# A change to a kernel

A Trainium2 kernel in raw Bass. Each change is traced through the code before it is run; then its result is given, and at the end why.

## The inputs

From the reference program:

~~~python
kernel_name = 'mk_hybrid_d1_jaxref_r8_58bbe9'
~~~

The reference program's inputs, by name, type and shape:

~~~text
L0_attn_a_x: float32 [16, 256, 128]
L0_attn_a_wq: float32 [16, 64, 128]
L0_attn_a_wk: float32 [16, 64, 128]
L0_attn_a_wv: float32 [16, 64, 128]
L0_attn_a_wo: float32 [128, 1024]
L0_attn_b_Wq: float32 [128, 128]
L0_attn_b_Wk: float32 [128, 128]
L0_attn_b_Wv: float32 [128, 128]
L0_attn_b_Wo: float32 [128, 128]
L0_attn_b_bo: float32 [128]
L0_ffn_slot_init: float32 [64, 128]
L0_ffn_w1: float32 [256, 64]
L0_ffn_b1: float32 [64]
L0_ffn_w2: float32 [64, 64]
L0_ffn_b2: float32 [64]
L0_ffn_tau: float32 [1]
L0_ffn_Wih: float32 [384, 128]
L0_ffn_Whh: float32 [384, 128]
L0_ffn_bih: float32 [384]
L0_ffn_bhh: float32 [384]
L0_ffn_wq: float32 [128, 32]
L0_ffn_bq: float32 [32]
L0_ffn_wk: float32 [128, 32]
L0_ffn_bk: float32 [32]
L0_ffn_wv: float32 [128, 128]
L0_ffn_bv: float32 [128]
L0_ffn_ln_g: float32 [128]
L0_ffn_ln_b: float32 [128]
L0_ffn_wvp: float32 [128, 128]
L0_ffn_bvp: float32 [128]
L0_ffn_wo: float32 [128, 128]
L0_ffn_bo: float32 [128]
~~~

## The kernel

This version passes the check below. Parts that the changes do not touch are left out, as marked.

~~~python
import concourse.bass as bass
from concourse import mybir
from contextlib import ExitStack
import numpy as np
F32 = mybir.dt.float32
F16 = mybir.dt.float16
BF16 = mybir.dt.bfloat16
ACT = mybir.ActivationFunctionType
ALU = mybir.AluOpType
X_AXIS = mybir.AxisListType.X
NB, SEQ, D = 16, 256, 128
NT = NB * SEQ // 128
QT = SEQ // 128
H = 16
EA = 64
EB = D // H
GA = H // 4
NS, TOPK, DQ, DH = 64, 8, D // 4, D // 2
EPS = 1e-5
V_UP = 32.0
CHUNKS = 2
CB = NB // CHUNKS
CT = CB * QT
PAIRS = CB // 2
MASKED = -1e30
TAKEN = -3e38
W = EA + 1
ROLLS = H // 2
class Chain:
    def __init__(self, eng, sem):
        self.eng, self.sem, self.count, self.looped = eng, sem, 0, 0
    def link(self, ins):
        self.count += 1
        ins.then_inc(self.sem, 1)
        self.eng.wait_ge(self.sem, self.looped + self.count)
    def enter(self, trip, per):
        self.looped, self.before, self.per = trip * per, self.count, per
    def leave(self, trips):
        assert self.count - self.before == self.per, (self.count - self.before, self.per)
        self.looped, self.count = 0, self.before + trips * self.per
def a_steps(first=False, last=False):
    steps = []
    for g in range(GA):
        prepare = not (last and g == GA - 1)
        begun = not (first and g == 0)
        def put(cond, *new):
            steps.extend((kind, g, n) for kind, n in new if cond)
# ... lines 48 to 69 left out
def b_steps(par, former=True, before=True, ahead=True, ahead2=True):
    one, two = ahead, ahead2
    steps = []
    def put(cond, *names):
        if cond:
            steps.extend((n[0], par, n[1]) if isinstance(n, tuple) else (n, par, 0) for n in names)
    put(True, "soft")
    put(two, "norm")
    put(one, "v", ("roll", 0), ("roll", 1))
    put(before, "yt")
    put(former, ("gather", 1), "normal")
    put(two, "apply")
# ... lines 82 to 85 left out
    put(True, "sumexp")
    put(one, ("roll", 4), ("dots", 0), ("roll", 5))
    put(before, "add")
    put(one, ("roll", 6), ("flip", 0))
    put(two, "xt")
    put(one, ("roll", 7), ("dots", 1))
    put(True, ("gather", 0))
    put(two, "qk")
    put(one, ("flip", 1))
    return steps
A_PROLOGUE = [("norm", 3, 0), ("apply", 3, 0), ("xt", 3, 0), ("qk", 3, 0), ("qk", 3, 1), ("lo", 3, 0),
              ("lo", 3, 1), ("masks", 3, 0), ("max", 3, 0), ("v", 3, 0), ("vlo", 3, 0), ("masks", 3, 1), ("max", 3, 1)]
A_EPILOGUE = [("turn", 0, 0), ("pv", 0, 0), ("pv", 0, 1), ("normal", 0, 0), ("turn", 1, 0), ("project", 1, 0)]
B_PROLOGUE = [("norm", 0, 0), ("apply", 0, 0), ("xt", 0, 0), ("qk", 0, 0), ("v", 1, 0)]
for m in range(ROLLS):
    B_PROLOGUE += [("roll", 1, m)] + ([("dots", 1, m // 4)] if m % 4 == 3 else [])
B_PROLOGUE += [("flip", 1, 0), ("flip", 1, 1), ("norm", 1, 0), ("apply", 1, 0), ("xt", 1, 0), ("qk", 1, 0)]
B_EPILOGUE = [("yt", 0, 0), ("project", 0, 0), ("gather", 0, 1), ("normal", 0, 0), ("ffn_stats", 0, 0), ("add", 0, 0),
              ("ffn_apply", 0, 0), ("yt", 1, 0), ("project", 1, 0), ("add", 1, 0)]
R_STEPS = ("qk", "v", "turn", "project", "xt", "yt")
def fills_of(steps):
    return [s for s in steps if s[0] in R_STEPS]
A_PLAN = [(A_PROLOGUE, -1, None), (a_steps(first=True), 0, None), (a_steps(), 1, NB - 2),
          (a_steps(last=True), NB - 1, None), (A_EPILOGUE, NB, None)]
B_PLAN = [(B_PROLOGUE, -1, None), (b_steps(0, former=False, before=False) + b_steps(1, before=False), 0, None),
# ... lines 111 to 113 left out
F_PLAN = [("stats", 1), ("hidden", 0), ("apply", 1), ("logits", 0), ("hidden", 1),
          ("logits", 1), ("top", 0), ("alpha", 0), ("read", 0), ("top", 1), ("slots", 0), ("inputs", 0), ("alpha", 1),
          ("read", 1), ("gates", 0), ("slots", 1), ("inputs", 1)]
LATER = ["gates", "candidate", "new", "qkv", "scores", "probs", "attend", "ynorm", "values", "out"]
# ... lines 118 to 120 left out
class Fill:
    def __init__(self, number, looped, former):
        self.bank, self.count, self.former = number % 2, number + 1 + looped, former
def run_plan(eng, plan, do, chain=None, per=0):
    number, history = 0, []
    for steps, index, trips in plan:
        mine = fills_of(steps)
        if trips:
            assert len(mine) % 2 == 0 and [f[0] for f in history[-2:]] == mine[-2:]
            with eng.Fori(0, trips) as i:
                if chain:
                    chain.enter(i, per)
                past, k = [(f, index - 1 + i) for f in mine[-2:]], 0
                for step in steps:
                    fill = None
                    if step[0] in R_STEPS:
                        fill = Fill(number + k, i * len(mine), past[-2])
                        past.append((step, index + i))
                        k += 1
                    do(step, index + i, fill)
            if chain:
                chain.leave(trips)
            history += [(f, index + trips - 1) for f in mine]
            number += trips * len(mine)
        else:
            for step in steps:
                fill = None
                if step[0] in R_STEPS:
                    fill = Fill(number, 0, history[-2] if len(history) >= 2 else None)
                    history.append((step, index))
                    number += 1
                do(step, index, fill)
PACK_NAMES = {
# ... lines 154 to 160 left out
def build(nc, x_in, w_in, shapes, scratch, out):
    ctx = ExitStack()
    with ctx:
        def sb(name, shape, dt=F32, stage=ctx):
            return stage.enter_context(nc.sbuf_tensor(name, shape, dt))
        def sem(name):
            return ctx.enter_context(nc.semaphore(name))
# ... lines 168 to 177 left out
                    **dict(zip("ab", shape[1:-1])))
                column += size
        ident, identb = w["ident"], w["identb"]
        ones = sb("ones", [128, 128])
        a_wqk_h, a_wqk_l = sb("a_wqk_h", [128, 8, 2, 128], F16), sb("a_wqk_l", [128, 8, 2, 128], F16)
        a_wv_h, a_wv_l = sb("a_wv_h", [128, H * EA], F16), sb("a_wv_l", [128, H * EA], F16)
        b_w_h, b_w_l = sb("b_w_h", [128, 3, 128], F16), sb("b_w_l", [128, 3, 128], F16)
# ... lines 185 to 192 left out
        X = sb("X", [128, NT, D])
        stats, mv = sb("stats", [128, NT, 6]), sb("mv", [128, NT, 2])
        veps, rstd = sb("veps", [128, NT]), sb("rstd", [128, NT])
        zeros, minus_m, shift = sb("zeros", [128, QT]), sb("minus_m", [128, QT]), sb("shift", [128, QT])
# ... lines 197 to 203 left out
        with ExitStack() as in_f:
# ... lines 205 to 208 left out
            CHUNK_BUFFERS = {
# ... lines 210 to 230 left out
        b_qt = sb("b_qt", [128, 2, SEQ])
        b_kh, b_kl = sb("b_kh", [128, 2, SEQ], F16), sb("b_kl", [128, 2, SEQ], F16)
        b_prod = sb("b_prod", [128, ROLLS, 2, SEQ])
        b_st = sb("b_st", [128, 2, 2 * SEQ])
        b_v = sb("b_v", [128, 2, QT, EB, 2 * H])
        b_e = sb("b_e", [128, 2, QT, H, H])
        b_m, b_rs = sb("b_m", [128, QT, H]), sb("b_rs", [128, 2, QT, H])
        b_w8 = sb("b_w8", [128, QT, H, EB, H])
        b_s = sb("b_s", [128, 2, QT, H * EB])
        b_o = sb("b_o", [128, QT, H, EB])
        b_y, b_yt = sb("b_y", [128, 2, QT, D]), sb("b_yt", [128, SEQ])
        banks = ctx.enter_context(nc.psum_tensor("PS", [128, 8, 512], F32))
        PS = [banks[:, i, :] for i in range(8)]
        R, T, M, O = PS[0:2], PS[2:4], PS[4:6], PS[6:8]
        TT, MM, OO = banks[:, 2:4, :], banks[:, 4:6, :], banks[:, 6:8, :]
# ... lines 246 to 250 left out
        set_mm, set_ev, consts_set = sem("set_mm"), sem("set_ev"), sem("consts_set")
        def mm3(pe, dst, ah, al, bh, bl, start, stop):
            pe.matmul(dst, ah, bh, start=start, stop=False, skip_group_check=True)
            pe.matmul(dst, ah, bl, start=False, stop=False, skip_group_check=True)
            return pe.matmul(dst, al, bh, start=False, stop=stop, skip_group_check=True)
        def wait(eng, semaphore, value):
            if not (isinstance(value, int) and value <= 0):
                eng.wait_ge(semaphore, value)
        def one_tile(t):
            return slice(t, t + 1) if isinstance(t, int) else bass.ds(t, 1)
        def norm_stats(dve, link, X, tile, n, o=0):
            for t in range(n):
                ins = dve.bn_stats(stats[:, o + t, :], X[:, one_tile(tile + t), :].rearrange("p a d -> p (a d)"))
            link(ins)
            dve.memset(gate[:, :], 0.0)
            for t in range(n):
                ins = dve.bn_aggr(mv[:, o + t, :], stats[:, o + t, :])
            return ins
        def norm_rstd(pool, link, n, o=0):
            link(pool.tensor_tensor(veps[:, o:o + n], mv[:, o:o + n, 1], eps[:, 0:n], ALU.add))
            return pool.tensor_tensor(rstd[:, o:o + n], veps[:, o:o + n], minus_half[:, 0:n], ALU.pow)
        def norm_apply(dve, X, tile, n, dst, o=0):
            for t in range(n):
                ins = dve.tensor_scalar(dst[:, t, 0:D], X[:, one_tile(tile + t), :].rearrange("p a d -> p (a d)"),
                                        mv[:, o + t, 0:1], rstd[:, o + t:o + t + 1], ALU.subtract, ALU.mult)
            return ins
# ... lines 277 to 281 left out
        def early_norm(dve, link, kind, rep):
            k = rep * CHUNKS + 1
            if kind == "ffn_stats":
                norm_stats(dve, link, X, 0, CT, CT).then_inc(f["stats"], 1)
            else:
                dve.wait_ge(f["rstd"], k)
                norm_apply(dve, X, 0, CT, f_xs[0], CT).then_inc(f["normed"], 1)
        def early_rstd(pool, link, rep):
            pool.wait_ge(f["stats"], rep * CHUNKS + 1)
            norm_rstd(pool, link, CT, CT).then_inc(f["rstd"], 1)
# ... lines 292 to 298 left out
        def a_read(step, b):
            kind, g, j = step
            u = GA * b + g
            return {"qk": (a_lo, 2 * (u + 1) + j + 1), "v": (a_values, u + 2),
                    "turn": (a_turned, u - 1), "project": (a_added, b), "xt": (a_xl, b + 2)}[kind]
        def half(par):
            return slice(64 * par, 64 * par + 64)
# ... lines 306 to 415 left out
            def do(step, b, fill):
                kind, g, j = step
                u = GA * b + g
                me, nx = g % 2, (g + 1) % 2
                if kind in ("xt", "qk", "v", "turn"):
                    act.wait_ge(a_filled, fill.count)
                    src = R[fill.bank]
                if kind == "xt":
                    act.activation(xh[:, :], src[:, 0:SEQ], ACT.Copy).then_inc(a_xh, 1)
                elif kind == "qk":
                    act.activation(a_qk_h[:, nx, j, :, :].rearrange("p z t -> p (z t)"), src[:, :],
                                   ACT.Copy).then_inc(a_hi, 1)
                elif kind == "v":
                    act.activation(a_vh[:, (g + 1) % GA, :, :, 0:EA], src[:, :].rearrange("p (t h e) -> p t h e", t=QT, h=4),
                                   ACT.Copy).then_inc(a_vhi, 1)
                elif kind == "exps":
                    act.wait_ge(a_exp_mm, 2 * u + j + 1)
                    act.activation((a_p0, a_p1)[j][:, me, :, :, :].rearrange("p a h q -> p a (h q)"),
                                   TT[:, :, 0:512 - 256 * j], ACT.Exp, scale=EA ** -0.5)
                elif kind == "exph":
                    act.activation((a_ph0, a_ph1)[j][:, me, :, :, :].rearrange("p a h q -> p a (h q)"),
                                   TT[:, :, 0:512 - 256 * j], ACT.Exp, scale=EA ** -0.5).then_inc(a_exped, 1)
                elif kind == "turn":
                    c = 2 * ((g - 2) % GA)
                    act.activation(a_ot[:, c:c + 2, :], src[:, :].rearrange("p (c t) -> p c t", c=2),
                                   ACT.Copy).then_inc(a_turned, 1)
            run_plan(act, A_PLAN, do)
        def a_vector(dve, chain):
            link, split = chain.link, {}
            def do(step, b, fill):
                kind, g, j = step
                u = GA * b + g
                me, nx = g % 2, (g + 1) % 2
                if kind in ("ffn_stats", "ffn_apply"):
                    early_norm(dve, link, kind, 0)
                elif kind == "norm":
                    if isinstance(b, int) and b == 0:
                        dve.wait_ge(x_late, 16)
                    norm_stats(dve, link, X, (b + 1) * QT, QT).then_inc(a_stats, 1)
                elif kind == "apply":
                    dve.wait_ge(a_rstd, b + 2)
                    norm_apply(dve, X, (b + 1) * QT, QT, xn).then_inc(a_normed, 1)
                elif kind == "xt":
                    dve.wait_ge(a_xh, b + 2)
                    dve.tensor_tensor(xl[:, :], R[fill.bank][:, 0:SEQ], xh[:, :], ALU.subtract).then_inc(a_xl, 1)
                elif kind == "qk":
                    split[j] = fill.bank
                elif kind == "lo":
                    dve.wait_ge(a_hi, 2 * (u + 1) + j + 1)
                    dve.tensor_tensor(a_qk_l[:, nx, j, :, :].rearrange("p z t -> p (z t)"), R[split[j]][:, :],
                                      a_qk_h[:, nx, j, :, :].rearrange("p z t -> p (z t)"),
                                      ALU.subtract).then_inc(a_lo, 1)
                elif kind == "v":
                    split[2] = fill.bank
                elif kind == "vlo":
                    dve.wait_ge(a_vhi, u + 2)
                    dve.tensor_tensor(a_vl[:, (g + 1) % GA, :, :, :], R[split[2]][:, :].rearrange("p (t h e) -> p t h e", t=QT, h=4),
                                      a_vh[:, (g + 1) % GA, :, :, 0:EA], ALU.subtract).then_inc(a_values, 1)
                elif kind == "max":
                    dve.wait_ge(a_max_mm, 2 * (u + 1) + j + 1)
                    dve.tensor_reduce(a_nm[:, nx, j, :].rearrange("p (a h) -> p a h", a=2)[:, :, 0:2],
                                      MM[:, :, 0:256 * (j + 1)].rearrange("p a (h k) -> p a h k", h=2),
                                      X_AXIS, ALU.max, negate=True).then_inc(a_maxed, 1)
                elif kind == "maxrow":
                    dve.wait_ge(a_row_mm, u + 1)
                    dve.tensor_copy(a_nmt[:, me, :], a_row[:, 0:SEQ]).then_inc(a_maxrow, 1)
                elif kind == "normal":
                    dve.wait_ge(a_pv, 2 * u)
                    o = OO[:, :, 0:4 * W].rearrange("p q (h e) -> p q h e", h=4)
                    link(dve.reciprocal(a_rs[:, :, :], o[:, :, :, EA:EA + 1].rearrange("p q h a -> p q (h a)")))
                    dve.tensor_tensor(a_o[:, nx, :, :, :], o[:, :, :, 0:EA],
                                      a_rs[:, :, :].unsqueeze(3).to_broadcast([128, QT, 4, EA]),
                                      ALU.mult).then_inc(a_normal, 1)
                elif kind == "project":
                    dve.wait_ge(a_filled, fill.count)
                    xb = X[:, bass.ds((b - 1) * QT, QT), :]
                    dve.tensor_tensor(xb, R[fill.bank][:, 0:SEQ].rearrange("p (t d) -> p t d", t=QT), xb,
                                      ALU.add).then_inc(a_added, 1)
            run_plan(dve, A_PLAN, do, chain, 1 + GA)
            dve.wait_ge(a_added, NB)
        def a_gpsimd(pool, chain):
            def do(step, b, fill):
                kind, g, j = step
                u = GA * b + g
                if kind == "ffn_stats":
                    early_rstd(pool, chain.link, 0)
                elif kind == "norm":
                    pool.wait_ge(a_stats, b + 2)
                    norm_rstd(pool, chain.link, QT).then_inc(a_rstd, 1)
                elif kind == "exph":
                    pool.wait_ge(a_exped, 2 * u + j + 1)
                    p, ph, pl = ((a_p0, a_ph0, a_pl0), (a_p1, a_ph1, a_pl1))[j]
                    pool.tensor_tensor(*(n[:, g % 2, :, :, :].rearrange("p a h q -> p (a h q)") for n in (pl, p, ph)),
                                       ALU.subtract).then_inc(a_split, 1)
            run_plan(pool, A_PLAN, do, chain, 1)
        b_filled = sem("b_filled")
        b_stats, b_rstd, b_normed = sem("b_stats"), sem("b_rstd"), sem("b_normed")
        b_xh, b_xl, b_hi, b_lo, b_values = sem("b_xh"), sem("b_xl"), sem("b_hi"), sem("b_lo"), sem("b_values")
        b_rolled, b_multiplied, b_dotted = sem("b_rolled"), sem("b_multiplied"), sem("b_dotted")
        b_shifted, b_exped, b_weighed, b_normal = sem("b_shifted"), sem("b_exped"), sem("b_weighed"), sem("b_normal")
        b_raised, b_flipped = sem("b_raised"), sem("b_flipped")
        b_gathered, b_summed, b_divided = sem("b_gathered"), sem("b_summed"), sem("b_divided")
        b_stored, b_loaded, b_turned, b_added = sem("b_stored"), sem("b_loaded"), sem("b_turned"), sem("b_added")
        def rolled_values(par, t, h0, n):
            v = b_v[:, par, t, 0:1, h0:h0 + 1]
            return bass.AP(v.tensor, v.offset, [list(v.ap[0]), [1, n], [2 * H, EB], [1, H]])
        def rolled_exps(par, t, h0, n):
            x = b_e[:, par, t, h0:h0 + 1, 0:1]
            return bass.AP(x.tensor, x.offset, [list(x.ap[0]), [H, n], [0, EB], [1, H]])
        def b_read(step, i):
            kind, par, j = step
            b = 2 * i + par
            return {"qk": (b_lo, b + 3), "v": (b_values, b + 2), "yt": (b_turned, b - 1), "project": (b_added, b - 1),
                    "xt": (b_xl, b + 3)}[kind]
        def b_tensor(pe):
            def do(step, i, fill):
# ... lines 532 to 534 left out
                if fill:
                    dst = R[fill.bank]
                    if fill.former:
                        wait(pe, *b_read(*fill.former))
                if kind == "xt":
                    pe.wait_ge(b_normed, b + 3)
                    for t in range(QT):
                        ins = pe.transpose(dst[:, t * 128:(t + 1) * 128], xn[:, t, :], ident[:, :])
                    ins.then_inc(b_filled, 1)
                elif kind == "qk":
                    pe.wait_ge(b_xl, b + 3)
                    for z in range(2):
                        ins = mm3(pe, dst[:, z * SEQ:(z + 1) * SEQ], b_w_h[:, z, :], b_w_l[:, z, :],
                                  xh[:, :], xl[:, :], z == 0, z == 1)
                    ins.then_inc(b_filled, 1)
                elif kind == "v":
                    for t in range(QT):
                        tok = slice(t * 128, t * 128 + 128)
                        ins = mm3(pe, dst[:, t * 128:(t + 1) * 128], xh[:, tok], xl[:, tok],
                                  b_w_h[:, 2, :], b_w_l[:, 2, :], t == 0, t == 1)
                    ins.then_inc(b_filled, 1)
                elif kind == "roll":
                    m = ROLLS * (b + 1) + j
                    if j == 0:
                        pe.wait_ge(b_lo, b + 2)
                    wait(pe, b_multiplied, m - 1)
                    for e in range(2):
                        pe.matmul(T[j % 2][:, e * SEQ:(e + 1) * SEQ], w["roll"][:, 2 * j + e, :], b_kh[:, nx, :],
# ... lines 563 to 566 left out
                elif kind == "dots":
                    pe.wait_ge(b_multiplied, ROLLS * (b + 1) + 4 * j + 4)
                    wait(pe, b_raised, 2 * b + j + 1)
                    for n in range(4):
                        ins = pe.matmul(M[j][32 * n:32 * n + 32, :], w["heads"][:, :],
                                        b_prod[:, 4 * j + n, :, :].rearrange("p e t -> p (e t)"), start=True, stop=True)
                    ins.then_inc(b_dotted, 1)
                elif kind == "flip":
                    pe.wait_ge(b_raised, 2 * (b + 1) + j + 1)
                    if j == 0:
                        wait(pe, b_shifted, b)
                    for t in range(QT):
                        for e in range(2):
                            ins = pe.matmul(O[nx][:, t * 256 + 128 * j:t * 256 + 128 * j + 128]
                                            .rearrange("p (n e h) -> p n e h", n=4, e=2)[:, :, e, :],
                                            b_st[:, j, e * SEQ + t * 128:e * SEQ + t * 128 + 128],
                                            ident[:, :].rearrange("p (n h) -> p n h", n=4)[:, :, 0:H],
                                            start=True, stop=True)
                    ins.then_inc(b_flipped, 1)
                elif kind == "yt":
                    pe.wait_ge(b_loaded, 16 * (b - 1))
                    for t in range(QT):
                        ins = pe.transpose(dst[:, t * 128:(t + 1) * 128], b_y[:, par, t, :], ident[:, :])
                    ins.then_inc(b_filled, 1)
                elif kind == "project":
                    pe.wait_ge(b_turned, b - 1)
                    for t in range(QT):
                        out_t = dst[:, t * 128:(t + 1) * 128]
                        pe.matmul(out_t, b_yt[:, t * 128:(t + 1) * 128], w["b_wo"][:, :], start=True, stop=False)
                        ins = pe.matmul(out_t, ones[0:1, :], w["b_bo"][:, :], start=False, stop=True)
                    ins.then_inc(b_filled, 1)
            run_plan(pe, B_PLAN, do)
        def b_scalar(act):
            def do(step, i, fill):
                kind, par, j = step
                b = 2 * i + par
                if kind in ("xt", "qk", "v", "yt"):
                    act.wait_ge(b_filled, fill.count)
                    src = R[fill.bank]
                if kind == "xt":
                    act.activation(xh[:, :], src[:, 0:SEQ], ACT.Copy).then_inc(b_xh, 1)
                elif kind == "qk":
                    act.activation(b_qt[:, par, :], src[:, 0:SEQ], ACT.Copy)
                    act.activation(b_kh[:, par, :], src[:, SEQ:2 * SEQ], ACT.Copy).then_inc(b_hi, 1)
                elif kind == "apply":
                    act.wait_ge(b_rstd, b + 3)
                    for t in range(QT):
                        ins = act.activation(xn[:, t, :], X[:, one_tile((b + 2) * QT + t), :].rearrange("p a d -> p (a d)"),
                                             ACT.Identity, scale=rstd[:, t:t + 1], bias=shift[:, t:t + 1])
                    ins.then_inc(b_normed, 1)
                elif kind == "v":
                    wait(act, b_weighed, 2 * b)
                    for n in range(2):
                        ins = act.activation(b_v[:, 1 - par, :, :, n * H:(n + 1) * H],
                                             src[:, 0:SEQ].rearrange("p (t h e) -> p t e h", t=QT, h=H), ACT.Copy)
                    ins.then_inc(b_values, 1)
                elif kind == "dots":
                    act.wait_ge(b_dotted, 2 * (b + 1) + j + 1)
                    act.activation(b_st[:, j, :], M[j][:, :], ACT.Copy).then_inc(b_raised, 1)
                elif kind == "soft":
                    act.wait_ge(b_shifted, b + 1)
                    act.activation(b_e[:, par, :, :, :], b_e[:, par, :, :, :], ACT.Exp, scale=EB ** -0.5).then_inc(b_exped, 1)
                elif kind == "yt":
                    act.activation(b_yt[:, :], src[:, 0:SEQ], ACT.Copy).then_inc(b_turned, 1)
            run_plan(act, B_PLAN, do)
        def b_vector(dve, chain):
            link, bank = chain.link, [None]
            def do(step, i, fill):
                kind, par, j = step
                b = 2 * i + par
                if kind in ("ffn_stats", "ffn_apply"):
                    early_norm(dve, link, kind, 1)
                elif kind == "norm":
                    norm_stats(dve, link, X, (b + 2) * QT, QT).then_inc(b_stats, 1)
                elif kind == "xt":
                    dve.wait_ge(b_xh, b + 3)
                    dve.tensor_tensor(xl[:, :], R[fill.bank][:, 0:SEQ], xh[:, :], ALU.subtract).then_inc(b_xl, 1)
                elif kind == "qk":
                    dve.wait_ge(b_hi, b + 3)
                    dve.tensor_tensor(b_kl[:, par, :], R[fill.bank][:, SEQ:2 * SEQ], b_kh[:, par, :],
                                      ALU.subtract).then_inc(b_lo, 1)
                elif kind == "roll":
                    dve.wait_ge(b_rolled, ROLLS * (b + 1) + j + 1)
                    if j % 4 == 0:
                        wait(dve, b_dotted, 2 * b + j // 4 + 1)
                    dve.tensor_tensor(b_prod[:, j, :, :], T[j % 2][:, :].rearrange("p (e t) -> p e t", e=2),
                                      b_qt[:, 1 - par, :].unsqueeze(1).to_broadcast([128, 2, SEQ]),
                                      ALU.mult).then_inc(b_multiplied, 1)
                elif kind == "soft":
                    dve.wait_ge(b_flipped, 2 * (b + 1))
                    sc = O[par][:, :].rearrange("p (t s h) -> p t h s", t=QT, s=H)
                    link(dve.tensor_reduce(b_m[:, :, :], sc, X_AXIS, ALU.max))
                    dve.tensor_tensor(b_e[:, par, :, :, :], sc, b_m[:, :, :].unsqueeze(3).to_broadcast([128, QT, H, H]),
                                      ALU.subtract).then_inc(b_shifted, 1)
                elif kind == "sumexp":
                    dve.wait_ge(b_exped, b + 1)
                    link(dve.tensor_reduce(b_rs[:, par, :, :], b_e[:, par, :, :, :],
                                           X_AXIS, ALU.add))
                    dve.reciprocal(b_rs[:, par, :, :].rearrange("p t h -> p (t h)"),
                                   b_rs[:, par, :, :].rearrange("p t h -> p (t h)")).then_inc(b_divided, 1)
                elif kind == "gather":
                    dve.wait_ge(b_weighed, 2 * b if j else 2 * b + 1)
                    ins = dve.tensor_reduce(b_s[:, par ^ j, j, :], b_w8[:, j, :, :, :].rearrange("p h e s -> p (h e) s"),
                                            X_AXIS, ALU.add)
                    ins.then_inc((b_gathered, b_summed)[j], 1)
                elif kind == "project":
                    bank[0] = R[fill.bank], fill.count
                elif kind == "add":
                    projected, count = bank[0]
                    dve.wait_ge(b_filled, count)
                    xb = X[:, bass.ds((b - 2) * QT, QT), :]
                    ins = dve.tensor_tensor(xb, projected[:, 0:SEQ].rearrange("p (t d) -> p t d", t=QT), xb, ALU.add)
                    ins.then_inc(b_added, 1)
            run_plan(dve, B_PLAN, do, chain, 2 * 3)
            dve.wait_ge(b_added, NB)
        def b_gpsimd(pool, chain):
            def do(step, i, fill):
                kind, par, j = step
                b = 2 * i + par
                if kind == "ffn_stats":
                    early_rstd(pool, chain.link, 1)
                elif kind == "norm":
                    pool.wait_ge(b_stats, b + 3)
                    pool.tensor_tensor(minus_m[:, :], zeros[:, :], mv[:, 0:QT, 0], ALU.subtract)
                    chain.link(norm_rstd(pool, chain.link, QT))
                    pool.tensor_tensor(shift[:, :], minus_m[:, :], rstd[:, 0:QT], ALU.mult).then_inc(b_rstd, 1)
                elif kind == "normal":
                    pool.wait_ge(b_summed, b)
                    pool.wait_ge(b_divided, b)
                    wait(pool, b_stored, 32 * (b - 1))
                    pool.tensor_tensor(b_o[:, :, :, :].rearrange("p t h e -> p (t h) e"),
                                       b_s[:, 1 - par, :, :].rearrange("p t (h e) -> p (t h) e", e=EB),
                                       b_rs[:, 1 - par, :, :].rearrange("p t h -> p (t h)").unsqueeze(2)
                                       .to_broadcast([128, QT * H, EB]), ALU.mult).then_inc(b_normal, 1)
                elif kind == "weigh":
                    if j == 0:
                        pool.wait_ge(b_exped, b + 1)
                        pool.wait_ge(b_values, b + 1)
                        wait(pool, b_gathered, b)
                    else:
                        wait(pool, b_summed, b)
                    pool.tensor_tensor(b_w8[:, j, :, :, :], rolled_values(par, j, 0, H), rolled_exps(par, j, 0, H),
                                       ALU.mult).then_inc(b_weighed, 1)
            run_plan(pool, B_PLAN, do, chain, 2 * 2)
        GROUPS = CT // 4
        def f_order(t):
            b, q = divmod(t, QT)
            return (b // 2) * 4 + q * 2 + b % 2
        def f_plan(do, rep):
            for kind, c in F_PLAN:
                do(kind, c, c + rep * CHUNKS + 1)
        def f_banks(c):
            return PS[4 * c:4 * c + 4], (PS[6:8], PS[4:6])[c]
        def f_tensor(pe, rep):
            def do(kind, c, k):
                v = chunk[c]
                B, L = f_banks(c)
# ... lines 724 to 817 left out
            def router(pe, c, k, n):
                pe.wait_ge(f["xt_ev"], (k - 1) * GROUPS + n + 1)
                wait(pe, f["gelu"], (k - 1) * GROUPS + n - 1 if (c or n >= 2) else 0)
                pe.matmul(PS[2 + n % 2][0:DH, :], w["w1a"][:, :], f_xt[:, n * 512:(n + 1) * 512],
                          start=True, stop=True).then_inc(f["h_mm"], 1)
            f_plan(do, rep)
        def f_scalar(act, rep):
            def do(kind, c, k):
                v = chunk[c]
                B = f_banks(c)[0]
                if kind == "hidden":
                    for n in range(GROUPS + 1):
                        if n < GROUPS:
                            act.wait_ge(f["xt_mm"], (k - 1) * GROUPS + n + 1)
                            act.activation(f_xt[:, n * 512:(n + 1) * 512], PS[n % 2][:, :], ACT.Copy).then_inc(f["xt_ev"], 1)
                        if n == 0 and c:
                            act.wait_ge(f["logit_mm"], k - 1)
                        if n >= 1:
                            act.wait_ge(f["h_mm"], (k - 1) * GROUPS + n)
                            act.activation(f_h[0:DH, (n - 1) * 512:n * 512], PS[2 + (n - 1) % 2][0:DH, :], ACT.Gelu,
                                           bias=c1[:, :]).then_inc(f["gelu"], 1)
                elif kind == "alpha":
                    act.wait_ge(f["shifted"], k)
                    act.activation(f_e[:, :, :], f_e[:, :, :], ACT.Exp).then_inc(f["logit_exp"], 1)
                elif kind == "read":
                    act.wait_ge(f["alt_mm"], k)
                    for n in range(2):
                        ins = act.activation(v["alt"][:, 4 * n:4 * n + 4, :].rearrange("p a s -> p (a s)"), B[2 + n][:, :],
                                             ACT.Copy)
                    ins.then_inc(f["alt_ev"], 1)
                elif kind == "inputs":
                    act.wait_ge(f["sit_mm"], k)
                    act.activation(v["sit"][:, :], B[0][:, :], ACT.Copy).then_inc(f["sit"], 1)
                elif kind == "gates":
                    act.wait_ge(f["gates"], k)
                    act.activation(v["r"][:, :], v["r"][:, :], ACT.Tanh, scale=0.5)
                    act.activation(v["zg"][:, :], v["zg"][:, :], ACT.Tanh, scale=0.5).then_inc(f["gates_tanh"], 1)
                elif kind == "candidate":
                    act.wait_ge(f["n_in"], k)
                    act.activation(v["n"][:, :], v["n"][:, :], ACT.Tanh, bias=w["bih"][:, 2:3]).then_inc(f["n_tanh"], 1)
                elif kind == "qkv":
                    act.wait_ge(f["qk_mm"], k)
                    act.activation(v["q"][:, :], B[0][0:DQ, :], ACT.Identity, bias=w["bqk"][0:DQ, :]).then_inc(f["q"], 1)
                elif kind == "scores":
                    act.wait_ge(f["score"], k)
                    act.activation(v["s"][:, :, :], v["s"][:, :, :], ACT.Exp, scale=DQ ** -0.5).then_inc(f["score_exp"], 1)
                elif kind == "probs":
                    act.wait_ge(f["pt_mm"], k)
                    act.activation(v["pt"][:, :], B[0][:, :], ACT.Copy).then_inc(f["pt"], 1)
                elif kind == "ynorm":
                    act.wait_ge(f["yt_mm"], k)
                    act.activation(v["yt"][:, :], B[2][:, :], ACT.Copy).then_inc(f["yt"], 1)
            f_plan(do, rep)
        def f_vector(dve, rep, chain):
            link = chain.link
            def pairs(ap):
                return ap.rearrange("p (a d) -> p a d", a=PAIRS)
            def slots(ap):
                return ap.rearrange("p (b s) -> p b s", s=NS)
            def do(kind, c, k):
                v = chunk[c]
                B, L = f_banks(c)
# ... lines 880 to 978 left out
                elif kind == "out":
                    for n in range(4):
# ... lines 981 to 984 left out
                        dve.tensor_tensor(xs, B[n][:, :].rearrange("p (a e) -> p a e", a=2), xs,
                                          ALU.add).then_inc(f["added"], 1)
            f_plan(do, rep)
            dve.wait_ge(f["added"], (rep + 1) * CHUNKS * 4)
        def f_gpsimd(pool, rep, chain):
            def do(kind, c, k):
                if kind == "stats":
                    pool.wait_ge(f["stats"], k)
                    norm_rstd(pool, chain.link, CT).then_inc(f["rstd"], 1)
                elif kind == "attend":
                    pool.wait_ge(f["ystats"], k)
                    norm_rstd(pool, chain.link, PAIRS, c * CT).then_inc(f["yrstd"], 1)
            f_plan(do, rep)
        def set_tensor(pe):
# ... lines 999 to 1008 left out
            pe.matmul(PS[5][:, 0:128], cmid_rows[:, :], w["wo"], start=True, stop=False)
            pe.matmul(PS[5][:, 0:128], ones[0:1, :], w["bo"], start=False, stop=True).then_inc(set_mm, 1)
            pe.wait_ge(consts_set, 1)
        def set_vector(dve, link):
# ... lines 1013 to 1020 left out
            dve.tensor_copy(bv_rows[:, :], PS[3][:, 0:128])
            dve.tensor_scalar(wcomb[:, :], PS[7][:, 0:128], w["ln_g"], None, ALU.mult).then_inc(set_ev, 1)
            link(dve.scalar_tensor_tensor(inv_tau[:, 0:1], w["tau"], -1.0, w["tau"], ALU.mult, ALU.max))
            link(dve.tensor_scalar(inv_tau[:, 0:1], inv_tau[:, 0:1], 0.1, None, ALU.add))
            link(dve.reciprocal(inv_tau[:, 1:2], inv_tau[:, 0:1]))
            dve.tensor_scalar(w2s[:, :], w["w2b"], inv_tau[:, 1:2], None, ALU.mult)
            link(dve.tensor_copy(b_w_h[:, :, :], w["b_wqkv"]))
            dve.tensor_tensor(b_w_l[:, :, :], w["b_wqkv"], b_w_h[:, :, :], ALU.subtract)
            dve.wait_ge(set_mm, 2)
            dve.tensor_tensor(c1[:, :], PS[4][0:DH, 0:1], w["b1"], ALU.add)
            dve.tensor_copy(crow[:, :], PS[5][:, 0:128]).then_inc(consts_set, 1)
        block = ctx.enter_context(nc.Block())
        @block.sync
        def _(sp):
            early = 2 * QT
            sp.dma_start(X[:, 0:early, :], x_in[:, 0:early, :]).then_inc(x_early, 16)
            for n in ("first", "masks"):
                sp.dma_start(packs[n][:, :], w_in[n]).then_inc(a_loaded, 16)
            sp.dma_start(X[:, early:NT, :], x_in[:, early:NT, :]).then_inc(x_late, 16)
            for n in ("rest", "rolls"):
                sp.dma_start(packs[n][:, :], w_in[n]).then_inc(w_loaded, 16)
            for b in range(NB):
                slot = scratch[b % 2]
                sp.wait_ge(b_normal, b + 1)
                if b >= 2:
                    sp.wait_ge(b_loaded, 16 * (b - 1))
# ... lines 1047 to 1050 left out
                if b >= 2:
                    sp.wait_ge(b_turned, b - 1)
                sp.dma_start(b_y[:, b % 2, :, :], slot.rearrange("(t g) s e -> t (g s e)", t=QT)
                             .rearrange("t (p d) -> p t d", d=D)).then_inc(b_loaded, 16)
# ... lines 1055 to 1077 left out
        def _(act):
            act.wait_ge(dve_set, 1)
            a_scalar(act)
            act.wait_ge(consts_set, 1)
            f_scalar(act, 0)
            b_scalar(act)
            f_scalar(act, 1)
# ... lines 1085 to 1103 left out
        def _(pe):
            pe.wait_ge(pool_set, 1)
            pe.wait_ge(dve_set, 1)
            a_tensor(pe)
            set_tensor(pe)
            f_tensor(pe, 0)
            b_tensor(pe)
            f_tensor(pe, 1)
# ... lines 1112 to 1115 left out
    roll = np.zeros((128, H, 128), np.float16)
# ... lines 1117 to 1129 left out
def kernel(**inputs):
    import concourse.bacc as bacc
    from concourse.bass_utils import run_bass_kernel_spmd
    def get(name):
        return np.asarray(inputs[name])
    def ffn(name):
        return get("L0_ffn_" + name)
    def column(v):
        return v.reshape(-1, 1)
    def flat_t(v):
        return v.reshape(H * EA, D).T
# ... lines 1141 to 1165 left out
    x_in = nc.dram_tensor("x_dram", list(x.shape), F32, kind="ExternalInput").ap()
    w_in = {}
    for pack, names in PACK_NAMES.items():
# ... lines 1169 to 1175 left out
        w_in[pack] = nc.dram_tensor(pack + "_dram", list(a.shape), mybir.dt.from_np(a.dtype), kind="ExternalInput").ap()
    out = nc.dram_tensor("out_dram", list(x.shape), F32, kind="ExternalOutput").ap()
    scratch = nc.dram_tensor("scratch_dram", [2, H, SEQ, EB], F32, kind="Internal").ap()
# ... lines 1179 to 1182 left out
~~~

## The check

Each version is built for the chip and then run in the instruction-level simulator with its race detector on. The run must end, and the outputs must be finite and agree with the reference within bounds. A version can fail by a data race, a semaphore race, a deadlock, NaN or inf, wrong values, a read of memory that it has not written, or a refusal by the build. The simulator fills memory that was never written with NaN and refuses most reads of bytes that still belong to an earlier tile. The race detector takes semaphore waits and drains, with what follows from them, as order. Queue order serves between TensorE's matmuls and transposes, except in the row-tile case below; on another engine it does not order a compute instruction's write after an earlier compute instruction's read, whatever the distance. It also counts as data races, when nothing orders them, two engines on one PSUM bank and 32-partition quadrant, reads included; two matmuls from different row tiles of one tiling mode into one bank and quadrant; and two Pool instructions in which different Q7 cores both read or both write the same 16 partitions, the cores being counted from each operand's start partition. A wait on an engine's compute instruction covers its earlier compute instructions. Most reads of SBUF or PSUM bytes last written under another tensor's name are refused, padding included.

## Change 1, to the kernel above

~~~diff
--- before.py
+++ after.py
@@ -73,9 +73,11 @@
     def put(cond, *names):
         if cond:
             steps.extend((n[0], par, n[1]) if isinstance(n, tuple) else (n, par, 0) for n in names)
+    put(one, "v", "early")
     put(True, "soft")
     put(two, "norm")
-    put(one, "v", ("roll", 0), ("roll", 1))
+    put(True, "shift")
+    put(one, ("roll", 0), ("roll", 1))
     put(before, "yt")
     put(former, ("gather", 1), "normal")
     put(two, "apply")
@@ -86,9 +88,9 @@
     put(True, "sumexp")
     put(one, ("roll", 4), ("dots", 0), ("roll", 5))
     put(before, "add")
-    put(one, ("roll", 6), ("flip", 0))
+    put(one, ("roll", 6), ("flip", 0), ("roll", 7))
     put(two, "xt")
-    put(one, ("roll", 7), ("dots", 1))
+    put(one, ("dots", 1))
     put(True, ("gather", 0))
     put(two, "qk")
     put(one, ("flip", 1))
@@ -96,7 +98,7 @@
 A_PROLOGUE = [("norm", 3, 0), ("apply", 3, 0), ("xt", 3, 0), ("qk", 3, 0), ("qk", 3, 1), ("lo", 3, 0),
               ("lo", 3, 1), ("masks", 3, 0), ("max", 3, 0), ("v", 3, 0), ("vlo", 3, 0), ("masks", 3, 1), ("max", 3, 1)]
 A_EPILOGUE = [("turn", 0, 0), ("pv", 0, 0), ("pv", 0, 1), ("normal", 0, 0), ("turn", 1, 0), ("project", 1, 0)]
-B_PROLOGUE = [("norm", 0, 0), ("apply", 0, 0), ("xt", 0, 0), ("qk", 0, 0), ("v", 1, 0)]
+B_PROLOGUE = [("norm", 0, 0), ("apply", 0, 0), ("xt", 0, 0), ("qk", 0, 0), ("v", 1, 0), ("early", 1, 0)]
 for m in range(ROLLS):
     B_PROLOGUE += [("roll", 1, m)] + ([("dots", 1, m // 4)] if m % 4 == 3 else [])
 B_PROLOGUE += [("flip", 1, 0), ("flip", 1, 1), ("norm", 1, 0), ("apply", 1, 0), ("xt", 1, 0), ("qk", 1, 0)]
@@ -234,7 +236,8 @@
         b_st = sb("b_st", [128, 2, 2 * SEQ])
         b_v = sb("b_v", [128, 2, QT, EB, 2 * H])
         b_e = sb("b_e", [128, 2, QT, H, H])
-        b_m, b_rs = sb("b_m", [128, QT, H]), sb("b_rs", [128, 2, QT, H])
+        b_nm, b_rs = sb("b_nm", [128, QT, H], BF16), sb("b_rs", [128, 2, QT, H])
+        b_bo_h, b_bo_l, ones_h = sb("b_bo_h", [1, D], F16), sb("b_bo_l", [1, D], F16), sb("ones_h", [1, 128], F16)
         b_w8 = sb("b_w8", [128, QT, H, EB, H])
         b_s = sb("b_s", [128, 2, QT, H * EB])
         b_o = sb("b_o", [128, QT, H, EB])
@@ -510,9 +513,10 @@
             run_plan(pool, A_PLAN, do, chain, 1)
         b_filled = sem("b_filled")
         b_stats, b_rstd, b_normed = sem("b_stats"), sem("b_rstd"), sem("b_normed")
+        b_q = sem("b_q")
         b_xh, b_xl, b_hi, b_lo, b_values = sem("b_xh"), sem("b_xl"), sem("b_hi"), sem("b_lo"), sem("b_values")
         b_rolled, b_multiplied, b_dotted = sem("b_rolled"), sem("b_multiplied"), sem("b_dotted")
-        b_shifted, b_exped, b_weighed, b_normal = sem("b_shifted"), sem("b_exped"), sem("b_weighed"), sem("b_normal")
+        b_maxed, b_shifted, b_exped, b_weighed, b_normal = sem("b_maxed"), sem("b_shifted"), sem("b_exped"), sem("b_weighed"), sem("b_normal")
         b_raised, b_flipped = sem("b_raised"), sem("b_flipped")
         b_gathered, b_summed, b_divided = sem("b_gathered"), sem("b_summed"), sem("b_divided")
         b_stored, b_loaded, b_turned, b_added = sem("b_stored"), sem("b_loaded"), sem("b_turned"), sem("b_added")
@@ -525,7 +529,7 @@
         def b_read(step, i):
             kind, par, j = step
             b = 2 * i + par
-            return {"qk": (b_lo, b + 3), "v": (b_values, b + 2), "yt": (b_turned, b - 1), "project": (b_added, b - 1),
+            return {"qk": (b_q, b + 3), "v": (b_values, b + 2), "yt": (b_turned, b - 1), "project": (b_added, b - 1),
                     "xt": (b_xl, b + 3)}[kind]
         def b_tensor(pe):
             def do(step, i, fill):
@@ -553,7 +557,12 @@
                         ins = mm3(pe, dst[:, t * 128:(t + 1) * 128], xh[:, tok], xl[:, tok],
                                   b_w_h[:, 2, :], b_w_l[:, 2, :], t == 0, t == 1)
                     ins.then_inc(b_filled, 1)
-                elif kind == "roll":
+                elif kind == "shift":
+                    pe.wait_ge(b_maxed, b + 1)
+                    pe.matmul(O[par][:, :].rearrange("p (t s h) -> p t s h", t=QT, s=H), identb[:, :],
+                              b_nm[:, :, :].unsqueeze(2).to_broadcast([128, QT, H, H]), start=False, stop=True,
+                              skip_group_check=True).then_inc(b_shifted, 1)
+                elif kind == "early" or kind == "roll" and j > 0:
                     m = ROLLS * (b + 1) + j
                     if j == 0:
                         pe.wait_ge(b_lo, b + 2)
@@ -574,14 +583,14 @@
                 elif kind == "flip":
                     pe.wait_ge(b_raised, 2 * (b + 1) + j + 1)
                     if j == 0:
-                        wait(pe, b_shifted, b)
+                        wait(pe, b_exped, b)
                     for t in range(QT):
                         for e in range(2):
                             ins = pe.matmul(O[nx][:, t * 256 + 128 * j:t * 256 + 128 * j + 128]
                                             .rearrange("p (n e h) -> p n e h", n=4, e=2)[:, :, e, :],
                                             b_st[:, j, e * SEQ + t * 128:e * SEQ + t * 128 + 128],
                                             ident[:, :].rearrange("p (n h) -> p n h", n=4)[:, :, 0:H],
-                                            start=True, stop=True)
+                                            start=j == 0 and t == 0 and e == 0, stop=False, skip_group_check=True)
                     ins.then_inc(b_flipped, 1)
                 elif kind == "yt":
                     pe.wait_ge(b_loaded, 16 * (b - 1))
@@ -590,13 +599,22 @@
                     ins.then_inc(b_filled, 1)
                 elif kind == "project":
                     pe.wait_ge(b_turned, b - 1)
+                    for bo in (b_bo_h, b_bo_l):
+                        pe.matmul(dst[:, 0:SEQ].rearrange("p (t d) -> p t d", t=QT), ones_h[:, :],
+                                  bo[:, :].unsqueeze(1).to_broadcast([1, QT, D]), start=bo is b_bo_h, stop=False,
+                                  skip_group_check=True)
                     for t in range(QT):
                         out_t = dst[:, t * 128:(t + 1) * 128]
-                        pe.matmul(out_t, b_yt[:, t * 128:(t + 1) * 128], w["b_wo"][:, :], start=True, stop=False)
-                        ins = pe.matmul(out_t, ones[0:1, :], w["b_bo"][:, :], start=False, stop=True)
+                        pe.matmul(out_t, ident[:, :], X[:, one_tile((b - 2) * QT + t), :].rearrange("p a d -> p (a d)"),
+                                  start=False, stop=False, skip_group_check=True)
+                    for t in range(QT):
+                        out_t = dst[:, t * 128:(t + 1) * 128]
+                        ins = pe.matmul(out_t, b_yt[:, t * 128:(t + 1) * 128], w["b_wo"][:, :], start=False,
+                                        stop=t == QT - 1, skip_group_check=True)
                     ins.then_inc(b_filled, 1)
             run_plan(pe, B_PLAN, do)
         def b_scalar(act):
+            bank = [None]
             def do(step, i, fill):
                 kind, par, j = step
                 b = 2 * i + par
@@ -606,8 +624,9 @@
                 if kind == "xt":
                     act.activation(xh[:, :], src[:, 0:SEQ], ACT.Copy).then_inc(b_xh, 1)
                 elif kind == "qk":
-                    act.activation(b_qt[:, par, :], src[:, 0:SEQ], ACT.Copy)
                     act.activation(b_kh[:, par, :], src[:, SEQ:2 * SEQ], ACT.Copy).then_inc(b_hi, 1)
+                    act.wait_ge(b_lo, b + 3)
+                    act.activation(b_qt[:, par, :], src[:, 0:SEQ], ACT.Copy).then_inc(b_q, 1)
                 elif kind == "apply":
                     act.wait_ge(b_rstd, b + 3)
                     for t in range(QT):
@@ -623,18 +642,28 @@
                 elif kind == "dots":
                     act.wait_ge(b_dotted, 2 * (b + 1) + j + 1)
                     act.activation(b_st[:, j, :], M[j][:, :], ACT.Copy).then_inc(b_raised, 1)
-                elif kind == "soft":
+                elif kind == "shift":
                     act.wait_ge(b_shifted, b + 1)
-                    act.activation(b_e[:, par, :, :, :], b_e[:, par, :, :, :], ACT.Exp, scale=EB ** -0.5).then_inc(b_exped, 1)
+                    act.activation(b_e[:, par, :, :, :], O[par][:, :].rearrange("p (t s h) -> p t h s", t=QT, s=H),
+                                   ACT.Exp, scale=EB ** -0.5).then_inc(b_exped, 1)
+                elif kind == "project":
+                    bank[0] = R[fill.bank], fill.count
+                elif kind == "add":
+                    projected, count = bank[0]
+                    act.wait_ge(b_filled, count)
+                    act.activation(X[:, bass.ds((b - 2) * QT, QT), :], projected[:, 0:SEQ]
+                                   .rearrange("p (t d) -> p t d", t=QT), ACT.Copy).then_inc(b_added, 1)
                 elif kind == "yt":
                     act.activation(b_yt[:, :], src[:, 0:SEQ], ACT.Copy).then_inc(b_turned, 1)
             run_plan(act, B_PLAN, do)
         def b_vector(dve, chain):
-            link, bank = chain.link, [None]
+            link = chain.link
             def do(step, i, fill):
                 kind, par, j = step
                 b = 2 * i + par
                 if kind in ("ffn_stats", "ffn_apply"):
+                    if kind == "ffn_stats":
+                        dve.wait_ge(b_added, NB // 2)
                     early_norm(dve, link, kind, 1)
                 elif kind == "norm":
                     norm_stats(dve, link, X, (b + 2) * QT, QT).then_inc(b_stats, 1)
@@ -647,6 +676,8 @@
                                       ALU.subtract).then_inc(b_lo, 1)
                 elif kind == "roll":
                     dve.wait_ge(b_rolled, ROLLS * (b + 1) + j + 1)
+                    if j == 0:
+                        dve.wait_ge(b_q, b + 2)
                     if j % 4 == 0:
                         wait(dve, b_dotted, 2 * b + j // 4 + 1)
                     dve.tensor_tensor(b_prod[:, j, :, :], T[j % 2][:, :].rearrange("p (e t) -> p e t", e=2),
@@ -655,9 +686,7 @@
                 elif kind == "soft":
                     dve.wait_ge(b_flipped, 2 * (b + 1))
                     sc = O[par][:, :].rearrange("p (t s h) -> p t h s", t=QT, s=H)
-                    link(dve.tensor_reduce(b_m[:, :, :], sc, X_AXIS, ALU.max))
-                    dve.tensor_tensor(b_e[:, par, :, :, :], sc, b_m[:, :, :].unsqueeze(3).to_broadcast([128, QT, H, H]),
-                                      ALU.subtract).then_inc(b_shifted, 1)
+                    dve.tensor_reduce(b_nm[:, :, :], sc, X_AXIS, ALU.max, negate=True).then_inc(b_maxed, 1)
                 elif kind == "sumexp":
                     dve.wait_ge(b_exped, b + 1)
                     link(dve.tensor_reduce(b_rs[:, par, :, :], b_e[:, par, :, :, :],
@@ -669,15 +698,7 @@
                     ins = dve.tensor_reduce(b_s[:, par ^ j, j, :], b_w8[:, j, :, :, :].rearrange("p h e s -> p (h e) s"),
                                             X_AXIS, ALU.add)
                     ins.then_inc((b_gathered, b_summed)[j], 1)
-                elif kind == "project":
-                    bank[0] = R[fill.bank], fill.count
-                elif kind == "add":
-                    projected, count = bank[0]
-                    dve.wait_ge(b_filled, count)
-                    xb = X[:, bass.ds((b - 2) * QT, QT), :]
-                    ins = dve.tensor_tensor(xb, projected[:, 0:SEQ].rearrange("p (t d) -> p t d", t=QT), xb, ALU.add)
-                    ins.then_inc(b_added, 1)
-            run_plan(dve, B_PLAN, do, chain, 2 * 3)
+            run_plan(dve, B_PLAN, do, chain, 2 * 2)
             dve.wait_ge(b_added, NB)
         def b_gpsimd(pool, chain):
             def do(step, i, fill):
@@ -1024,7 +1045,10 @@
             link(dve.tensor_scalar(inv_tau[:, 0:1], inv_tau[:, 0:1], 0.1, None, ALU.add))
             link(dve.reciprocal(inv_tau[:, 1:2], inv_tau[:, 0:1]))
             dve.tensor_scalar(w2s[:, :], w["w2b"], inv_tau[:, 1:2], None, ALU.mult)
+            dve.memset(ones_h[:, :], 1.0)
+            dve.tensor_copy(b_bo_h[:, :], w["b_bo"])
             link(dve.tensor_copy(b_w_h[:, :, :], w["b_wqkv"]))
+            dve.tensor_tensor(b_bo_l[:, :], w["b_bo"], b_bo_h[:, :], ALU.subtract)
             dve.tensor_tensor(b_w_l[:, :, :], w["b_wqkv"], b_w_h[:, :, :], ALU.subtract)
             dve.wait_ge(set_mm, 2)
             dve.tensor_tensor(c1[:, :], PS[4][0:DH, 0:1], w["b1"], ALU.add)
~~~

### Trace

1. The hunks, in order.
 - `b_steps`: `"v"` and a new `"early"` go first, a new `"shift"` follows `norm`, and `("roll", 7)` moves ahead of `xt`. Touches T, O and R order.
 - `B_PROLOGUE`: `("early", 1, 0)` follows `v`.
 - Buffers: `b_m` becomes BF16 `b_nm`; new `b_bo_h`, `b_bo_l`, `ones_h`, each one partition of F16.
 - Semaphores: `b_q`, `b_maxed`; `b_read` of `qk` now names `b_q`.
 - PE: `shift` matmul into O[par]; roll 0 issued as `early`; `flip` waits `b_exped` and uses one start per bank; `project` adds bias and X in PSUM.
 - ACT: `qk` copies K, waits `b_lo`, copies Q; `shift` does Exp from PSUM; `add` copies PSUM to X.
 - DVE: `ffn_stats` waits `b_added`; roll 0 waits `b_q`; `soft` is one reduce; `project`/`add` removed; chain count 2*2.
 - `set_vector`: fills the three constants.
 Lines 82-85 and 111-113 of the plans, the end of the roll branch and `f_tensor` are left out.

2. Is roll 0 issued exactly once? PE runs `kind == "early" or kind == "roll" and j > 0`, so `("roll", 0)` is skipped there and `early` has j = 0. The prologue and every `one` step hold one `early`. For b = -1, m = 0 and the waits are `b_lo >= 1` and none on `b_multiplied`. For b = 5, m = 48: `b_multiplied >= 47` means the previous rolls 0..6 are multiplied, and roll 6 was the last in T[0]. DVE may still read roll 7 from T[1], another bank. DVE's `b_rolled >= ROLLS * (b + 1) + j + 1` counts the same eight per batch. This closes.

3. Does roll 7 before `xt` create a cycle? PE: roll6, flip0, roll7, xt, dots1, qk, flip1. DVE: roll6, roll7, xt, gather0, qk. PE roll7 needs roll5 multiplied; dots1 needs all eight, and DVE reaches roll7 before its `xt`. Flip0 needs dots0 raised; ACT does dots0 before `add`, and `add` needs only `project`, a fill already due. No cycle appears.

4. Do the R fills keep order? The fills still run v, yt, project, xt, qk. The former of v is the previous xt (`b_xl`), of yt the previous qk (`b_q`), of project v (`b_values`), of xt yt (`b_turned`), of qk project (`b_added, b - 1`). At b = 6 PE's yt waits `b_q >= 8`; qk of step 5 serves batch 7 and raises `b_q` to 8. With v, xt, qk only, xt's former is qk, also `b_q`.

5. K/Q split. ACT copies K and raises `b_hi`; DVE reads the same bank, raising `b_lo`; ACT then waits `b_lo, b + 3` and copies Q. The two engines never share the bank at once, and PE refills after `b_q`. Can ACT overwrite `b_qt[:, par, :]` while DVE multiplies with it? Its readers are the rolls of step b-1, earlier on DVE than the `b_lo` awaited. The first reader, roll 0, waits `b_q >= b + 2`: 1 for b = -1, which prologue qk (b = -2) supplies. DVE's qk depends on gather0, hence on weigh and this step's Exp, all before ACT's qk.

6. ACT's v before Exp: `wait(act, b_weighed, 2 * b)` needs only the weighs of step b-1, which need Exp, gathers and values of steps up to b-1. No dependence on step b's Exp.

7. Does `shift` add to the right data? `flip` sets start only for j = t = e = 0. Its eight matmuls write 64 disjoint columns each, 512 in all, over 128 partitions. By the Trainium skill's PSUM page a first_mm clears bits over the bank and quadrants, and later matmuls overwrite where the bit is clear and set it. So after flip1 every column holds a plain score with its bit set, and `start=False` on shift accumulates. `b_nm` broadcast over s gives O[t,s,h] - max[t,h]. BF16 rounding of the max is constant over s, so softmax is unchanged.

8. Order on O. DVE soft waits `b_flipped >= 2(b+1)`, PE waits `b_maxed >= b+1`, ACT waits `b_shifted >= b+1`: one access at a time. Flip0 of step b overwrites O[nx], last read by Exp of step b-1; `wait(pe, b_exped, b)` closes it. Rewriting `b_nm`: soft(b) waits flips issued after shift(b-1) on PE, and PE matmuls complete in program order.

9. `b_e` is now written by ACT alone. Its old readers of batch b-2 are Pool weigh and DVE sumexp. ACT's v of step b has waited all weighs through b-1 where v exists; for the last step, gather1 of step b-1 on DVE waited `2 * (b - 1)` weighs and precedes soft(b), from which the Exp follows. Sumexp(b-2) precedes soft(b) too. DVE sumexp and Pool weigh wait `b_exped`. Ordered.

10. The removed soft link: did it guard anything else on DVE? `stats`/`mv` reuse is ordered by b_stats, Pool, ACT apply, PE, b_xh and DVE xt. Reuse of `b_rs` follows gather1's wait on `b_weighed` and Pool's earlier `normal`; the exact place of weigh is unprinted, but those waits are unchanged. `b_prod` keeps its `b_dotted` waits. Per parity, links are one in `norm_stats` and one in sumexp: two, so 2*2 agrees with the assert in `leave`.

11. `project`: first bias matmul has start=True over columns 0:256 and all 128 output partitions; the low bias, both identity-by-X products and both `b_yt` products follow with start=False. The sum is X + bias + y·Wo. Bias parts share dtype F16, the rest uses FP32 operands. Both operands of each bias product sit in partition 0; one-row products mixed with full-height ones already stood here. Tile (b-2)*QT+t is batch 0 at b = 2, batch 15 at b = 17.

12. X ordering. ACT's `add` waits `b_filled, count`, covering PE's read of X. DVE's statistics and ACT's apply of that batch precede through b_stats, b_rstd, b_normed. PE's X read follows DVE's first FFN phase through `b_lo`. `ffn_stats` reads tiles 0..15, batches 0..7; `b_added >= NB // 2` = 8 covers them, and by the printed epilogue batches 0..13 are due, so it is reachable.

13. Phase end: can f_tensor overwrite the R bank that ACT's last `add` reads? `ffn_apply` signals early, and f_tensor's waits are left out. An order after the old DVE add must come from `b_added` or from a DVE signal after it; `dve.wait_ge(b_added, NB)` stands before f_vector, so either still orders ACT's add. O's last Exp is covered by PE's final yt through `b_loaded`, `b_normal`, `b_divided`.

14. Constants. `b_bo_h` is copied before `link(dve.tensor_copy(b_w_h...))`, whose wait covers it, then read by the `b_bo_l` subtract. PE's `consts_set` wait covers all three. The load wait for `w["b_bo"]` in `set_vector` is left out. Growth is about 0.7 KiB per partition; no total can be formed. A max reduce into BF16 adds nothing up, and DVE, PE and ACT operands lie in legal memories.

15. Weighing: no fault follows from the printed lines. The riskiest new access is the accumulate of `shift` into O[par] followed by ACT's read, closed by the single start in `flip` and by `act.wait_ge(b_shifted, b + 1)`. The remaining doubt is the unprinted load wait and f_tensor. The forecast is a pass.

Verdict before the run: it passes the check (chance of passing: 83 in 100).

### Result

The version read memory that it had not written, or went out of bounds.

~~~text
RuntimeError: Attempt to read data for sbuf tensor ones_h (id: 118) accessed memory that's potentially conflicting with
  - f_n0 (line 167, 
~~~

## Trying a fix

The cut message says that a read of `ones_h` (id 118) meets bytes conflicting with `f_n0`; line 167 belongs to `f_n0`. `set_vector` fills `ones_h`, `b_bo_h` and `b_bo_l` before `f_tensor(pe, 0)`, yet the change allocates them with the B working buffers, after `with ExitStack() as in_f:`. That stage likely closes in the left-out lines, so B buffers reuse its bytes. The first FFN then writes `f_n0` before `project` reads `ones_h`. Step 14 orders the fill through `consts_set` but misses this overwrite. The constants need bytes that live through FFN 0 and B. Beside `b_w_h` and `b_w_l`, filled by the same routine and read in the same phase, they have them. The two bias halves share the slip; `b_nm` is written within B.

~~~diff
--- before.py
+++ after.py
@@ -185,4 +185,5 @@
         a_wv_h, a_wv_l = sb("a_wv_h", [128, H * EA], F16), sb("a_wv_l", [128, H * EA], F16)
         b_w_h, b_w_l = sb("b_w_h", [128, 3, 128], F16), sb("b_w_l", [128, 3, 128], F16)
+        b_bo_h, b_bo_l, ones_h = sb("b_bo_h", [1, D], F16), sb("b_bo_l", [1, D], F16), sb("ones_h", [1, 128], F16)
         w2s = sb("w2s", [NS + 1, NS])
         inv_tau = sb("inv_tau", [NS + 1, 2])
@@ -238,5 +239,4 @@
         b_e = sb("b_e", [128, 2, QT, H, H])
         b_nm, b_rs = sb("b_nm", [128, QT, H], BF16), sb("b_rs", [128, 2, QT, H])
-        b_bo_h, b_bo_l, ones_h = sb("b_bo_h", [1, D], F16), sb("b_bo_l", [1, D], F16), sb("ones_h", [1, 128], F16)
         b_w8 = sb("b_w8", [128, QT, H, EB, H])
         b_s = sb("b_s", [128, 2, QT, H * EB])
~~~

The three constants now stand before the FFN stage opens, so no buffer of a later stage takes their bytes, and the values filled in `set_vector` reach every `project`. Counts and waits stay as they are. The move adds 3 * 256 = 768 bytes per partition beneath the staged buffers; the space total cannot be formed from the printed lines. A fault in the new accumulation or in the left-out FFN waits could still show. A pass is likelier. Chance of passing: 83 in 100.

The patched version passed the check.

The pass confirms that the move cures the fault, with no added wait; the patched version was not run on a chip. It gives up no part of the change. The allocation of `f_n0` is left out, so that it shares bytes with `ones_h` rests on the message. No run moved `ones_h` alone, so the need to move `b_bo_h` and `b_bo_l` is unproven.

## Why change 1 failed

The check's rule decides the case: most reads of SBUF or PSUM bytes last written under another tensor's name are refused, this read of `ones_h` among them. A wait on the first write does not lift it, since the later write under the other name stays the last one.

Before the change, `project` multiplied `ones[0:1, :]` by `w["b_bo"][:, :]`. `ones` is allocated ahead of `in_f`, so the first feed-forward phase did not take its bytes.

A chip would be harmed, by the code and the message together: the product with `ones_h` would use feed-forward data as ones, giving a wrong bias (not run).

The trace in hindsight. Step 14 went wrong. It asked when the constants are written and closed on "PE's `consts_set` wait covers all three". That orders the write before the read, but nothing keeps the bytes intact in between. It took a tensor allocated among the b buffers to be private from `set_vector` on.

The printed code gave signs of the reuse. The `b_qt` line is dedented out of `with ExitStack() as in_f:`, `sb` takes a `stage` argument, and `f_tensor(pe, 0)` runs between `set_tensor(pe)` and `b_tensor(pe)`. The set-up results `b_w_h` and `b_w_l` were allocated ahead of `in_f`. In the passing kernel the printed writes to b buffers all come inside the b phase.

Step 15 followed with "no fault follows from the printed lines", missed the same signs, and named the `shift` accumulate as the riskiest access; its forecast of a pass is false. Steps 7 and 8 had that access right: the single start in `flip` and the waits on `b_maxed` and `b_shifted` are unchanged in the patched version, which passed.

To carry over. When a change adds a buffer that is filled in one phase and read in a later one, check that no other tensor written in between occupies its bytes. A wait on the write does not protect the bytes afterwards.
